# A change to a kernel

A Trainium2 kernel in raw Bass. Each change is traced through the code before it is run; then its result is given, and at the end why.

## The inputs

From the reference program:

~~~python
kernel_name = 'mk_decoder_postln_d1_seqx_r8_0944d7'
~~~

The reference program's inputs, by name, type and shape:

~~~text
x: float32 [4, 256, 256]
ctx_1024: float32 [4, 256, 128]
L0_attn_wq: float32 [256, 256]
L0_attn_bq: float32 [256]
L0_attn_wk: float32 [256, 256]
L0_attn_bk: float32 [256]
L0_attn_wv: float32 [256, 256]
L0_attn_bv: float32 [256]
L0_attn_wg: float32 [256, 256]
L0_attn_bg: float32 [256]
L0_attn_wo: float32 [256, 256]
L0_attn_bo: float32 [256]
L0_attn_gn_w: float32 [256]
L0_attn_gn_b: float32 [256]
L0_attn_gamma: float32 [16]
L0_xattn_in_proj_w: float32 [256, 128]
L0_xattn_conv_w: float32 [256, 4]
L0_xattn_conv_b: float32 [256]
L0_xattn_x_proj_w: float32 [40, 256]
L0_xattn_dt_proj_w: float32 [256, 8]
L0_xattn_dt_proj_b: float32 [256]
L0_xattn_A_log: float32 [256, 16]
L0_xattn_D: float32 [256]
L0_ffn_Wg: float32 [8, 256]
L0_ffn_W1: float32 [896, 256]
L0_ffn_W2: float32 [256, 896]
L0_ffn_W3: float32 [896, 256]
L0_ffn_A1: float32 [8, 32, 256]
L0_ffn_B1: float32 [8, 896, 32]
L0_ffn_A2: float32 [8, 32, 896]
L0_ffn_B2: float32 [8, 256, 32]
L0_ffn_A3: float32 [8, 32, 256]
L0_ffn_B3: float32 [8, 896, 32]
~~~

## The kernel

This version passes the check below. Parts that the changes do not touch are left out, as marked.

~~~python
import concourse.bass as bass
from concourse import mybir
from contextlib import ExitStack
B, S, H = 4, 256, 256
P = 128
NT, NH2 = S // P, H // P
HEADS, DH = 16, 16
GH = P // DH
DI, DS, DR, DC = 256, 16, 8, 4
E, R, F = 8, 32, 896
FM = F // P
EPS = 1e-5
NR = 2 * E + 2
# ... lines 14 to 22 stand in the diff
               ("dtb", 2), ("D", 2), ("alog", 2 * DS)):
    VEC[_n] = (_at, _at + _w)
    _at += _w
NVEC = _at
# ... lines 27 to 33 left out
BLOCK = F // 2
BLOCKS = len(SPLIT) * 2 * F // BLOCK
PER_W = 2 * F // BLOCK
FF_PIECES = [("W1",), ("W3",), ("B3",), ("A1", "A3"), ("A2",), ("W2",), ("B2",)]
PER = dict(
    x_in=16, xn_in=16, ctx_in=16, bc_out=16, b_in0=64, b_in1=64, c_in0=64, c_in1=64, y_out=16,
    conv_in=3, conv_step=6, conv_tanh=1, u_ready=1, dbl_ready=1, dt_parts=4, dt_exp=1, dt_log=1, dt_step=4,
    du_ready=1, decay_ready=2 * DS, drive_ready=UNITS, state_ready=UNITS, out_ready=UNITS,
    y_init=2, y_part=UNITS + 1, zT_ready=1,
    q_ready=2, qm_ready=2, qd_ready=1, k_ready=2, gate_lin=2, gate_tanh=1, gate_ready=1, v_ready=4, kd_ready=1,
    kv_ready=1, sc_ready=8, av_done=4, gn_step=12, gn_pow=1, ro_lin=2, ro_ready=1, xb_ready=1,
# ... lines 45 to 50 left out
)
# ... lines 52 to 58 stand in the diff
G_MEAN, G_VAR, G_OUT, G_Z = range(8, 12)
def order(b):
    return (FIRST, SECOND, LATER, LATER)[b]
# ... lines 62 to 64 left out
SPARES = [("V", 3), ("K", 3), ("G", 3), ("V", 2), ("K", 2), ("G", 2)]
# ... lines 66 to 72 left out
XF_BANK_LAST = [1, 0, 2, 0, 2, 2] + [(1, 0, 3, 4)[m % 4] for m, _ in MAIN]
# ... lines 74 to 84 stand in the diff
DOWNS_LAST = {9: (0,), 10: (1,), 11: (2,)}
# ... lines 86 to 95 left out
def decoder_layer(nc, x, xT, ctxT, vec, rows, gamma, wattn, wssm, wdt, wroute, wff, wsp, out):
# ... lines 97 to 100 left out
    AX = mybir.AxisListType
    with ExitStack() as ctx:
        def sb(name, *shape, dtype=f32):
# ... lines 104 to 110 stand in the diff
        bc_dram = nc.dram_tensor("bc_dram", (B, 2 * DS, S), f32, kind="Internal").ap()
        vec_sb = sb("vec_sb", P, NVEC)
        rows_sb = sb("rows_sb", P, 2, H)
        bv_row, bo_row = (rows_sb[:, i, :] for i in range(2))
        wattn_sb = sb("wattn_sb", P, 5, 2, H)
        wq, wk, wv, wg, wo = (wattn_sb[:, i] for i in range(5))
        wssm_sb = sb("wssm_sb", P, DI + 2 * (DR + 2 * DS))
        w_in = wssm_sb[:, 0:DI]
        w_xp = wssm_sb[:, DI:].rearrange("p (j r) -> p j r", j=2)
        wdt_sb = sb("wdt_sb", DR, DI)
        wroute_sb = sb("wroute_sb", P, 2, E)
# ... lines 122 to 127 left out
        def v_(name):
            a, b_ = VEC[name]
            return vec_sb[:, a:b_]
        wsplit = sb("wsplit", P, 2, len(SPLIT), 2, F, dtype=f32r)
        ident = sb("ident", P, P)
        headblk = sb("headblk", P, P)
        headavg = sb("headavg", P, P)
        bgh = sb("bgh", P, 2)
        cwh = sb("cwh", P, 2, DC)
        cbh = sb("cbh", P, 2)
# ... lines 138 to 144 stand in the diff
        xpad = sb("xpad", P, 2, S + DC - 1)
# ... lines 146 to 156 left out
        decay = sb("decay", P, 2, UN, S)
        bT = sb("bT", P, NT, DS)
        ring = sb("ring", P, RING, UN, S)
        dt_pos = ring[:, 3]
# ... lines 161 to 163 left out
        xT_sb = sb("xT_sb", P, 2, S)
# ... lines 165 to 167 left out
        parity = sb("parity", P, 2)
# ... lines 169 to 174 left out
        vpad = sb("vpad", P, NT, 2, H)
        kv = sb("kv", P, 2, P)
        sc = sb("sc", P, 2, 4, P)
        kd = sc[:, 0, 0:2].rearrange("p a i -> p (a i)")
        gst = sb("gst", P, 2, 6)
        gmv = sb("gmv", P, 2, 2)
        geps = sb("geps", P, 2, 2)
# ... lines 182 to 216 left out
        t1 = sb("t1", P, NT)
# ... lines 218 to 224 stand in the diff
        b3_raw = [ap.rearrange("p k t -> p (k t)") for ap in (keep[:], xsum[:], cv[:], u[:])]
# ... lines 226 to 246 left out
        gen = [ps(f"gen{i}", P, 512) for i in range(2)]
        xf = [ps(f"xf{i}", P, 2, S) for i in range(2)]
        a2p = [ps(f"a2p{i}", P, 2, S) for i in range(2)]
        ret = ps("ret", P, 2, S)
        acc = ps("acc", P, 2, S)
# ... lines 252 to 256 left out
        drives = [xf[0], xf[1], a2p[1]]
        dub = [brow[:, 0], brow[:, 1], crow[:, 0], crow[:, 1]]
# ... lines 259 to 266 stand in the diff
            sem[n] = ctx.enter_context(nc.semaphore(n))
        block = ctx.enter_context(nc.Block())
        def raw_block(w, c):
            return b3_raw[c][:, 0:BLOCK] if w == 3 else raw[w % 2][:, c * BLOCK:(c + 1) * BLOCK]
        def gen_at(b, i):
            return i % 2 if i < g_sc(b) + 8 else 0
# ... lines 273 to 280 left out
        def need(eng, name, b, n):
            value = (GEN_BASE[b] if name == "gen_filled" else b * PER[name]) + n
            if value > 0:
                eng.wait_ge(sem[name], value + (name in GIVEN))
# ... lines 285 to 294 left out
        def of(ap, b):
            return ap[b]
        def v3(ap, n):
            return ap.rearrange("p (t n) -> p t n", n=n)
        def batches(eng, first, stage):
            first(0, 1)
            for b in range(1, B):
                stage(b, b - 1, b + 1 if b + 1 < B else None)
# ... lines 303 to 336 stand in the diff
                            sp.wait_ge(sem["duT_filled"], 1)
                            sp.wait_ge(sem["bT_filled"], 1)
                            need(sp, "y_init", 0, 2)
                            for c in range(PER_W):
                                sp.dma_start(b3_raw[c][:, 0:BLOCK], wsp[3][:, c * BLOCK:(c + 1) * BLOCK]
                                             ).then_inc(sem["w_rawb"], 16)
# ... lines 343 to 346 left out
                        sp.dma_start(wff_sb[:, a:z], wff[:, a:z]).then_inc(sem["w_ff"], 16)
# ... lines 348 to 375 left out
            def spread(b):
                need(sp, "dbl_ready", b, 1)
                sp.dma_start(of(bc_dram, b), dbl[DR:, :]).then_inc(sem["bc_out"], 16)
                need(sp, "bc_out", b, 16)
                for c in range(DS // UN):
# ... lines 381 to 386 left out
                    sp.dma_start(crow[:, c % 2], of(bc_dram, b)[DS + c * UN:DS + (c + 1) * UN].partition_broadcast(P)
                                 ).then_inc(sem[f"c_in{c % 2}"], 16)
# ... lines 389 to 395 stand in the diff
                    spill()
                need(sp, "r1_ready", b - 1, 1)
                sp.dma_start(xn_sb[:], of(x, b)).then_inc(sem["xn_in"], 16)
# ... lines 399 to 401 left out
# ... lines 402 to 408 stand in the diff
# ... lines 409 to 414 left out
# ... lines 415 to 429 stand in the diff
            pool.memset(spread_raw, 0.0).then_inc(pc, 1)
            pool.wait_ge(pc, 8)
            pool.affine_select(out=blk, in_=blk, compare_op=ALU.is_ge, fill=0.0, base=DH - 1,
                               pattern=[[DH, GH], [0, DH]], channel_multiplier=-1).then_inc(pc, 1)
            pool.memset(vpad[:], 0.0).then_inc(pc, 1)
# ... lines 435 to 446 left out
            def drive_unit(b, i):
# ... lines 448 to 454 left out
                pool.tensor_tensor(ring[:, i % RING], du[:, j].unsqueeze(1).broadcast_to([P, UN, S]),
                                   brow[:, c % 2], ALU.mult).then_inc(sem["drive_ready"], 1)
            def times_c(b, i):
# ... lines 458 to 460 left out
# ... lines 461 to 466 stand in the diff
                pool.wait_ge(sem[name], at + c + 1)
                pool.tensor_tensor(wflat[:, 1, w, cs], raw_block(w, c), wflat[:, 0, w, cs], ALU.subtract
                                   ).then_inc(sem["w_low"], 1)
# ... lines 470 to 480 stand in the diff
                need(pool, ready, b, n)
                pool.tensor_tensor(dst[:], src[:], mhalf[:], ALU.pow).then_inc(sem[done], 1)
            def first_times_c(b, i):
# ... lines 484 to 488 left out
                pool.tensor_tensor(unit, unit, first_c[:, c * UN:(c + 1) * UN], ALU.mult).then_inc(sem["out_ready"], 1)
            def gated(b):
                need(pool, "ro_lin", b, 2)
# ... lines 492 to 499 stand in the diff
# ... lines 500 to 513 left out
                    pool.tensor_tensor(du[:], delta[:], u[:], ALU.mult).then_inc(sem["du_ready"], 1)
# ... lines 515 to 555 left out
            pool.wait_ge(pc, CONSTS)
# ... lines 557 to 566 stand in the diff
                    need(act, "dt_step", b, 4)
                to = decay_of(b, i)
                if b == 0 or i not in BANKED:
                    need(act, "state_ready", b, {9: 4, 12: 5, 14: 10}.get(i, max(i - 1, 0)) if b > 0 else max(i - 1, 0))
                elif i == BANKED[0]:
                    need(act, "sc_ready", b, 8)
                else:
                    need(act, "out_ready", b, max(k for k in BANKED if k < i) + 1)
                if b > 0 and i in BANKED:
                    act.activation(to[:, :, 0:1], mhalf[:].unsqueeze(2), ACT.Copy, scale=0.0)
                for n in range(UN):
                    s_ = c * UN + n
                    act.activation(to[:, n, 1:], delta[:, j, 1:], ACT.Exp, scale=nega[:, j, s_:s_ + 1]
                                   ).then_inc(sem["decay_ready"], 1)
            def bank(b, name):
                i = g_sc(b) + G_Z if name == "Z" else order(b).index(name)
                need(act, "gen_filled", b, i + 1)
                return v3(gen[gen_at(b, i)][:], S)
# ... lines 585 to 592 stand in the diff
                need(act, "conv_step", b, 6)
                act.activation(cth, cv[:], ACT.Tanh).then_inc(sem["conv_tanh"], 1)
            def queries(b):
                g = bank(b, "Q")
                need(act, "qd_ready", b, 0)
# ... lines 598 to 604 stand in the diff
                g = bank(b, "DBL")
                need(act, "bc_out", b, 0)
                act.activation(dbl[:], g[0:DR + 2 * DS, 0], ACT.Copy).then_inc(sem["dbl_ready"], 1)
            def positive(b, g):
                for j in range(2):
                    act.activation(dt_pos[:, j], g[:, j], ACT.Relu, bias=v_("dtb")[:, j:j + 1]).then_inc(sem["dt_parts"], 1)
            def softplus(b):
                softplus_exp(b)
                softplus_log(b)
            def softplus_exp(b):
# ... lines 615 to 622 stand in the diff
                need(act, "dt_exp", b, 1)
# ... lines 624 to 630 stand in the diff
                for t in range(2):
                    act.activation(glin[:, t], g[:, t], ACT.Identity, bias=bgh[:, t:t + 1], scale=0.5
                                   ).then_inc(sem["gate_lin"], 1)
# ... lines 634 to 654 left out
            def masked(b, t):
                if b > 0:
                    need(act, "gen_filled", b - 1, g_sc(b - 1) + 8)
                if b == 1 and t == 0:
                    act.wait_ge(sem["k_out"], 32)
                    act.wait_ge(sem["g_out"], 32)
                need(act, "q_ready", b, t + 1)
                for a in range(2):
                    last = act.activation(qm[:, t, a], q_sb[:, t], ACT.Copy, scale=parity[:, a:a + 1])
                last.then_inc(sem["qm_ready"], 1)
            def split_high(w, c):
                if c == 0:
                    if w == 3:
                        act.wait_ge(sem["w_rawb"], 16 * PER_W)
                    else:
                        act.wait_ge(sem["w_raw0"], 32)
                act.activation(wflat[:, 0, w, c * BLOCK:(c + 1) * BLOCK], raw_block(w, c), ACT.Copy
                               ).then_inc(sem["act_high"], 1)
            def fetch(w):
                act.wait_ge(sem["w_low"], PER_W)
                act.dma_start(raw[w % 2], wsp[w]).then_inc(sem[f"w_raw{w % 2}"], 16)
            def rates(b):
                act.wait_ge(sem["bT_filled"], 1)
                act.activation(bT[:], bT_ps[:, 0, 0:NT * DS].rearrange("p (t n) -> p t n", t=NT), ACT.Copy
                               ).then_inc(sem["bT_ready"], 1)
# ... lines 680 to 711 left out
            def z_input(b, r1):
                normed(b, r1, x1, "r1_shift", "x1_ready")
                need(act, "x1_ready", b, 2)
# ... lines 715 to 742 stand in the diff
# ... lines 743 to 760 left out
                act.wait_ge(sem["w_low"], 3 * PER_W)
# ... lines 762 to 802 left out
                act.wait_ge(sem["w_low"], BLOCKS - PER_W + 1)
                act.wait_ge(sem["dve_low"], PER_W - 1)
# ... lines 805 to 863 left out
        def _(pe):
            def mm(o, l, r, **kw):
                return pe.matmul(o, l, r, skip_group_check=True, **kw)
# ... lines 867 to 888 left out
            def gen_bank(b, name, n):
                i = order(b).index(name)
# ... lines 891 to 901 stand in the diff
                    need(pe, "sc_ready", 0, 8)
                    need(pe, "ro_lin", 0, 2 * s)
                elif SPARES[s - 2][0] == "K":
# ... lines 905 to 930 left out
                last.then_inc(sem["gen_filled"], 1)
# ... lines 932 to 936 left out
                last.then_inc(sem["gen_filled"], 1)
            def rates(b):
                need(pe, "u_ready", b, 1)
                for t in range(NT):
                    for j in range(2):
                        last = mm(bT_ps[:, 0, t * DS:(t + 1) * DS], u[:, j, t * P:(t + 1) * P], w_xp[:, j, DR:DR + DS],
                                  start=(j == 0), stop=(j == 1))
                last.then_inc(sem["bT_filled"], 1)
# ... lines 945 to 962 left out
            def step_size(b):
                g = gen_bank(b, "DT", S)
                need(pe, "dbl_ready", b, 1)
                for j in range(2):
# ... lines 967 to 977 stand in the diff
                for t in range(2):
# ... lines 979 to 992 stand in the diff
                              start=(first and t == 0), stop=last)
                return done
            def start_y(b, fb):
# ... lines 996 to 1001 stand in the diff
# ... lines 1002 to 1007 left out
            def base(fb, n):
# ... lines 1009 to 1015 stand in the diff
                    for t in range(2):
                        for i, (wp, xp) in enumerate(PARTS):
# ... lines 1018 to 1029 left out
                        pe.wait_ge(sem["act_high"], 2 * PER_W)
                        pe.wait_ge(sem["w_low"], BLOCKS - PER_W + 1)
                        pe.wait_ge(sem["dve_low"], PER_W - 1)
# ... lines 1033 to 1061 left out
            def scores(b, r):
                t = r // 2
                if r == 0:
                    keys_in(pe, b)
                need(pe, "qm_ready", b, t + 1)
                for k in range(2):
                    gen_free(b, g_sc(b) + 2 * r + k)
                for chunk in range(2):
                    cs = slice(chunk * P, (chunk + 1) * P)
                    for k in range(2):
                        i, w = 2 * r + k, 2 * (r % 2) + k
                        rows = slice(32 * w, 32 * w + 32)
                        done = mm(gen[gen_at(b, g_sc(b) + i)][:, chunk * S:(chunk + 1) * S].rearrange("p (a i) -> p a i", a=2),
                                  kT[rows, t, cs], qm[rows, t, :, cs], start=True, stop=True)
                        if chunk == 1:
                            done.then_inc(sem["gen_filled"], 1)
# ... lines 1078 to 1110 left out
                last.then_inc(sem["gen_filled"], 1)
# ... lines 1112 to 1115 left out
                   ).then_inc(sem["gen_filled"], 1)
# ... lines 1117 to 1119 left out
                mm(gen[gen_at(b, g_sc(b) + G_VAR)][:, 0:2], headavg[:], gsq[:], start=True, stop=True).then_inc(sem["gen_filled"], 1)
            def attention_out(b):
# ... lines 1122 to 1127 left out
                last.then_inc(sem["gen_filled"], 1)
            def expert_inputs(half, w):
                for t in range(2):
                    for k in range(2):
# ... lines 1132 to 1162 stand in the diff
                    else:
                        add_states(b, i - 1)
                    if i == 5:
                        group_mean(b)
# ... lines 1167 to 1172 stand in the diff
                    if i == 14:
# ... lines 1174 to 1192 left out
                pe.wait_ge(sem["w_route"], 16)
# ... lines 1194 to 1219 left out
                pe.wait_ge(sem["w_ff"], 16 * len(FFW))
# ... lines 1221 to 1315 left out
            batches(pe, first, stage)
# ... lines 1317 to 1339 stand in the diff
                    i = order(b).index(i)
                else:
                    i = g_sc(b) + i
# ... lines 1343 to 1356 stand in the diff
                dve.wait_ge(sem["spare_filled"], s + 1)
# ... lines 1358 to 1361 left out
                for t in range(NT):
                    for p_ in range(2):
                        dve.tensor_tensor(pairs(vpad[:, t, p_])[:, :, p_], pairs(spare_ps[s % 2][:, t])[:, :, p_],
                                          pairs(bv_row)[:, :, p_], ALU.add).then_inc(sem["spare_v_ready"], 1)
# ... lines 1366 to 1372 stand in the diff
                        dve.tensor_tensor(pairs(vpad[:, t, p_])[:, :, p_], pairs(g[:, t])[:, :, p_],
                                          pairs(bv_row)[:, :, p_], ALU.add).then_inc(sem["v_ready"], 1)
            def token_keys(b):
                g = bank(b, "KN", H)
# ... lines 1377 to 1385 stand in the diff
                need(dve, "dt_step", b, 1)
                dve.tensor_tensor(dt_w[:], dt_e, dt_w[:], ALU.subtract).then_inc(sem["dt_step"], 1)
            def step_sum(b):
                step_add(b)
                step_last(b)
            def step_add(b):
                need(dve, "dt_step", b, 2)
                need(dve, "dt_log", b, 1)
                dve.tensor_tensor(dt_w[:], dt_w[:], dt_ln[:], ALU.add).then_inc(sem["dt_step"], 1)
            def step_last(b):
                need(dve, "dt_step", b, 3)
# ... lines 1397 to 1404 stand in the diff
                dve.scalar_tensor_tensor(gate[:], gth[:], 1.0, glin_of(b)[:], ALU.add, ALU.mult).then_inc(sem["gate_ready"], 1)
# ... lines 1406 to 1423 left out
            def decayed(b, i):
                need(dve, "gen_filled", b, g_sc(b) + i + 1)
                need(dve, "av_done", b, i // 2)
                dve.tensor_tensor(sc[:, i % 2].rearrange("p (c a) i -> p c a i", c=2),
                                  gen[gen_at(b, g_sc(b) + i)][:].rearrange("p (c a i) -> p c a i", c=2, a=2),
                                  dmask[:, 2 * i:2 * i + 2].unsqueeze(1).broadcast_to([P, 2, 2, P]),
                                  ALU.mult).then_inc(sem["sc_ready"], 1)
# ... lines 1431 to 1464 left out
            def first_scan(b, i):
# ... lines 1466 to 1470 left out
                dve.tensor_tensor_scan(flat(ring[:, i % RING]), flat(decay[:, i % 2]), flat(drives[i % 3][:]), 0.0,
# ... lines 1472 to 1497 stand in the diff
# ... lines 1498 to 1544 left out
                dve.wait_ge(sem["w_low"], BLOCKS - PER_W + 1)
# ... lines 1546 to 1610 left out
            def split_high(w, c):
                if c == 0:
                    dve.wait_ge(sem[f"w_raw{w}"], 16)
                dve.tensor_copy(wflat[:, 0, w, c * BLOCK:(c + 1) * BLOCK], raw_block(w, c)
                                ).then_inc(sem[HIGH_SEM[w][0]], 1)
# ... lines 1616 to 1620 left out
                                  ).then_inc(sem["dve_low"], 1)
# ... lines 1622 to 1740 left out
def kernel(**inputs):
# ... lines 1742 to 1751 left out
    vecs = np.concatenate([cols(g(n)) for n in ("attn_bq", "attn_bk", "attn_bg", "attn_gn_w", "attn_gn_b", "xattn_conv_w",
                                                "xattn_conv_b", "xattn_dt_proj_b", "xattn_D", "xattn_A_log")], axis=1)
    rows = np.stack([g("attn_bv"), g("attn_bo")])
    wattn = np.concatenate([cols(g(n)) for n in ("attn_wq", "attn_wk", "attn_wv", "attn_wg", "attn_wo")], axis=1)
    wssm = np.concatenate([flatT(g("xattn_in_proj_w")), cols(flatT(g("xattn_x_proj_w")))], axis=1)
# ... lines 1757 to 1760 left out
    arrays = {
# ... lines 1762 to 1768 stand in the diff
# ... lines 1769 to 1775 left out
~~~

## The check

Each version is built for the chip and then run in the instruction-level simulator with its race detector on. The run must end, and the outputs must be finite and agree with the reference within bounds. A version can fail by a data race, a semaphore race, a deadlock, NaN or inf, wrong values, a read of memory that it has not written, or a refusal by the build. The simulator fills memory that was never written with NaN and refuses most reads of bytes that still belong to an earlier tile.

## Change 1, to the kernel above

~~~diff
--- before.py
+++ after.py
@@ -14,9 +14,9 @@
 UN = 2
 UNITS = 2 * DS // UN
 RING = 4
-SKEW = 16
-MASKS = 16 * (P // SKEW + 2)
 CONSTS = 18 + E
+EYE, PADDED, BLOCKED = 3, 2, 9
+MASKS = HEADS + 2
 VEC = {}
 _at = 0
 for _n, _w in (("bq", 2), ("bk", 2), ("bg", 2), ("gnw", 2), ("gnb", 2), ("cw", 2 * DC), ("cb", 2),
@@ -52,7 +52,8 @@
 GIVEN = ("xs_used", "xsum_ready", "r3_ready", "a2_ready", "xs_ready", "s_ready", "q3_ready", "y_out")
 READ = dict(IN=("conv_in", 3), Q=("q_ready", 2), K=("k_ready", 2), V=("v_ready", 4), DBL=("dbl_ready", 1),
             KN=("kd_ready", 1), DT=("dt_parts", 4), GATE=("gate_lin", 2), KV=("kv_ready", 1))
-FIRST = ("IN", "Q", "DBL", "DT", "K", "V", "KN", "GATE", "KV")
+FIRST = ("IN", "Q", "DBL", "DT", "KN")
+H_K, H_V, H_G, H_KV = range(1, 5)
 SECOND = ("IN", "Q", "DBL", "DT", "K", "V", "KN", "KV")
 LATER = ("IN", "Q", "DBL", "DT", "KN", "KV")
 GEN_END = [("sc_ready", i + 1) for i in range(8)] + [("gn_step", 6), ("gn_step", 9), ("r1_ready", 1), ("zT_ready", 1)]
@@ -74,11 +75,11 @@
 FILLED_LAST = (0, 1, 4, 5)
 def xf_bank(fb, i):
     return (XF_BANK_LAST if fb == B - 1 else XF_BANK)[i]
-HIGH_DVE = {1: (1, 0), 2: (1, 1), 3: (1, 2), 4: (1, 3)}
+HIGH_DVE = {2: (1, 0), 3: (1, 1), 4: (1, 2), 5: (1, 3)}
 HIGH_ACT = {5: (3, 0), 6: (3, 1), 7: (3, 2), 8: (3, 3), 9: (2, 0), 10: (2, 1), 11: (2, 2), 12: (2, 3)}
-LOW_POOL = {0: (0, 2), 1: (0, 3), 2: (1, 0), 3: (1, 1), 4: (1, 2), 5: (1, 3),
+LOW_POOL = {0: (0, 2), 1: (0, 3), 3: (1, 0), 4: (1, 1), 5: (1, 2), 6: (1, 3),
             8: (3, 0), 9: (3, 1), 10: (3, 2), 11: (3, 3), 12: (2, 0)}
-HIGH_SEM = {0: ("dve_high", 0), 1: ("dve_high", PER_W), 2: ("act_high", PER_W), 3: ("act_high", 0)}
+HIGH_SEM = {0: ("pool_high", 0), 1: ("dve_high", 0), 2: ("act_high", PER_W), 3: ("act_high", 0)}
 SCANS = [[], [0], [1], [2], [3, 4], [5, 6], [7], [8, 9], [10], [11, 12], [13, 14], [15], [], []]
 SUMS = [[], [], [], [0], [1, 2], [3, 4], [5], [6, 7], [8], [9, 10], [11], [12], [13, 14], [15]]
 DOWNS = {9: (0,), 10: (1, 2), 11: (3,), 12: (4,)}
@@ -104,7 +105,6 @@
             return ctx.enter_context(nc.sbuf_tensor(name, list(shape), dtype))
         def ps(name, *shape):
             return ctx.enter_context(nc.psum_tensor(name, list(shape), f32))
-        pow_dram = nc.dram_tensor("pow_dram", (HEADS, SKEW, 2 * P), f32, kind="Internal").ap()
         k_dram = nc.dram_tensor("k_dram", (2, P, 2, S), f32, kind="Internal").ap()
         g_dram = nc.dram_tensor("g_dram", (2, P, 2, S), f32, kind="Internal").ap()
         v_dram = nc.dram_tensor("v_dram", (2, P, NT, 2, H), f32, kind="Internal").ap()
@@ -138,7 +138,8 @@
         nega = sb("nega", P, 2, DS)
         slots8 = sb("slots8", P, E)
         mhalf = sb("mhalf", P, 2)
-        gamma_sb = sb("gamma_sb", HEADS, 1)
+        gamma_b = sb("gamma_b", P, HEADS)
+        gamma_c = sb("gamma_c", P, 2)
         dmask = sb("dmask", P, HEADS, P)
         qdec = sb("qdec", P, 2, P)
         ctx_sb = sb("ctx_sb", P, S)
@@ -218,7 +219,6 @@
         t2 = sb("t2", P, NT)
         top = sb("top", P, NT, 2)
         keep = sb("keep", P, NT, H)
-        powrow = keep[0:HEADS, 0]
         xsum = sb("xsum", P, 2, S)
         work = sb("work", P, 14 * S)
         raw = [work[:, i * 2 * F:(i + 1) * 2 * F] for i in range(2)]
@@ -259,8 +259,8 @@
         first_c = am[:].bitcast(f32).rearrange("p a k n t -> p (a k n) t")
         wflat = wsplit[:].rearrange("p q w t f -> p q w (t f)")
         sem = {n: ctx.enter_context(nc.semaphore(n)) for n in PER}
-        for n in ("w_vec", "w_rows", "w_gamma", "w_attn", "w_ssm", "w_dt", "w_route", "w_ff", "pow_out", "mask_in",
-                  "pool_const", "dve_const", "act_const", "pow_step", "spread_const", "w_raw0", "w_raw1", "w_rawb", "act_high", "dve_high", "w_low", "dve_low", "c_first0", "c_first1",
+        for n in ("w_vec", "w_rows", "w_gamma", "w_decay", "w_q", "w_k", "w_v", "w_g", "w_o", "w_ssm", "w_dt", "w_route", "w_ff", "eye_filled", "mask_ready", "head_filled", "pool_high",
+                  "pool_const", "dve_const", "act_const", "spread_const", "w_raw0", "w_raw1", "w_rawb", "act_high", "dve_high", "w_low", "dve_low", "c_first0", "c_first1",
                   "bT_filled", "bT_ready", "duT_filled", "dub_ready",
                   "gen_filled", "g1_filled", "x_spare2", "x_spare3", "spare_filled", "spare_k_ready", "spare_g_ready",
                   "spare_v_ready", "k_out", "g_out", "v_out", "k_back", "g_back", "v_back"):
@@ -303,34 +303,34 @@
             stage(None, B - 1, None)
         @block.sync
         def _(sp):
+            def attention_weight(i, name):
+                sp.dma_start(wattn_sb[:, i], wattn[:, i * 2 * H:(i + 1) * 2 * H].rearrange("p (k n) -> p k n", k=2)
+                             ).then_inc(sem[name], 16)
+            sp.dma_start(vec_sb[:], vec).then_inc(sem["w_vec"], 16)
+            sp.dma_start(wssm_sb[:], wssm).then_inc(sem["w_ssm"], 16)
+            attention_weight(0, "w_q")
+            sp.dma_start(xT_sb[:], xT[0]).then_inc(sem["x_in"], 16)
+            attention_weight(1, "w_k")
+            attention_weight(2, "w_v")
+            sp.dma_start(wdt_sb[:], wdt).then_inc(sem["w_dt"], 16)
             for name in GIVEN:
                 sp.sem_inc(sem[name], 1)
-            sp.dma_start(vec_sb[:], vec).then_inc(sem["w_vec"], 16)
-            sp.dma_start(ctx_sb[:], ctxT[0]).then_inc(sem["ctx_in"], 16)
-            sp.dma_start(wssm_sb[:], wssm).then_inc(sem["w_ssm"], 16)
-            sp.dma_start(gamma_sb[:], gamma).then_inc(sem["w_gamma"], 16)
-            sp.dma_start(wdt_sb[:], wdt).then_inc(sem["w_dt"], 16)
-            sp.dma_start(xT_sb[:], xT[0]).then_inc(sem["x_in"], 16)
-            sp.dma_start(wattn_sb[:], wattn).then_inc(sem["w_attn"], 16)
             sp.dma_start(rows_sb[:], rows.partition_broadcast(P)).then_inc(sem["w_rows"], 16)
+            attention_weight(3, "w_g")
             sp.dma_start(xn_sb[:], x[0]).then_inc(sem["xn_in"], 16)
-            sp.wait_ge(sem["pow_step"], 9)
-            sp.dma_start(pow_dram, powrow.unsqueeze(1).broadcast_to([HEADS, SKEW, 2 * P])).then_inc(sem["pow_out"], 16)
-            def masks():
-                sp.wait_ge(sem["pow_out"], 16)
-                for k in range(0, P, SKEW):
-                    sp.dma_start(dmask[k:k + SKEW],
-                                 bass.AP(tensor=pow_dram.tensor, offset=P - 1 - k,
-                                         ap=[[2 * P - 1, SKEW], [2 * P * SKEW, HEADS], [1, P]])).then_inc(sem["mask_in"], 16)
-                for t in range(2):
-                    sp.dma_start(qdec[:, t], bass.AP(tensor=pow_dram.tensor, offset=t * GH * 2 * P * SKEW + P,
-                                                     ap=[[2 * P * SKEW, GH], [2 * P, DH], [1, P]])).then_inc(sem["mask_in"], 16)
-                sp.dma_start(wroute_sb[:], wroute).then_inc(sem["w_route"], 16)
+            attention_weight(4, "w_o")
+            sp.dma_start(wroute_sb[:], wroute).then_inc(sem["w_route"], 16)
+            def first_rows():
+                need(sp, "bc_out", 0, 16)
+                for k, (s0, s1) in enumerate(((0, 2 * UN), (2 * UN, DS))):
+                    sp.dma_start(first_c[:, s0:s1], of(bc_dram, 0)[DS + s0:DS + s1].partition_broadcast(P)
+                                 ).then_inc(sem[f"c_first{k}"], 16)
             def feed_forward_weights(piece):
                 for name in FF_PIECES[piece]:
                     if name in SPLIT:
                         i = SPLIT.index(name)
                         if i == 1:
+                            first_rows()
                             sp.wait_ge(sem["spread_const"], 1)
                         if i == 3:
                             sp.wait_ge(sem["c_first0"], 16)
@@ -389,7 +389,10 @@
             def reload(b):
                 need(sp, "gen_filled", b - 1, order(b - 1).index("IN") + 1)
                 sp.dma_start(ctx_sb[:], of(ctxT, b)).then_inc(sem["ctx_in"], 16)
-                need(sp, "gen_filled", b - 1, order(b - 1).index(("GATE", "V", "Q")[b - 1]) + 1)
+                if b == 1:
+                    sp.wait_ge(sem["head_filled"], H_G)
+                else:
+                    need(sp, "gen_filled", b - 1, order(b - 1).index((None, "V", "Q")[b - 1]) + 1)
                 sp.dma_start(xT_sb[:], of(xT, b)).then_inc(sem["x_in"], 16)
                 if b == 1:
                     spare_inputs()
@@ -402,7 +405,6 @@
             def store(fb):
                 need(sp, "y_ready", fb, 2)
                 sp.dma_start(of(out, fb), yo[:]).then_inc(sem["y_out"], 16)
-            masks()
             for piece in range(len(FF_PIECES)):
                 feed_forward_weights(piece)
             reload(1)
@@ -415,15 +417,15 @@
         @block.gpsimd
         def _(pool):
             pc = sem["pool_const"]
-            pool.memset(powrow, 0.0).then_inc(sem["pow_step"], 1)
+            pool.memset(ident[:], 0.0).then_inc(pc, 1)
             pool.memset(xpad[:], 0.0).then_inc(pc, 1)
-            pool.memset(ident[:], 0.0).then_inc(pc, 1)
+            pool.wait_ge(pc, 1)
+            pool.affine_select(out=ident[:], in_=ident[:], compare_op=ALU.not_equal, fill=1.0, base=0,
+                               pattern=[[-1, P]], channel_multiplier=1).then_inc(pc, 1)
             pool.memset(headblk[:], 1.0).then_inc(pc, 1)
             pool.memset(mhalf[:], -0.5).then_inc(pc, 1)
             pool.memset(decay[:], 0.0).then_inc(pc, 1)
-            pool.wait_ge(pc, 5)
-            pool.affine_select(out=ident[:], in_=ident[:], compare_op=ALU.not_equal, fill=1.0, base=0,
-                               pattern=[[-1, P]], channel_multiplier=1).then_inc(pc, 1)
+            pool.wait_ge(pc, 4)
             blk = headblk[:].rearrange("p (g r) -> p g r", r=DH)
             pool.affine_select(out=blk, in_=blk, compare_op=ALU.is_ge, fill=0.0, base=0,
                                pattern=[[-DH, GH], [0, DH]], channel_multiplier=1).then_inc(pc, 1)
@@ -461,6 +463,10 @@
                 need(pool, "out_ready", b, i)
                 unit = ring[:, i % RING]
                 pool.tensor_tensor(unit, unit, crow[:, c % 2], ALU.mult).then_inc(sem["out_ready"], 1)
+            def split_high(c):
+                if c == 0:
+                    pool.wait_ge(sem["w_raw0"], 16)
+                pool.tensor_copy(wflat[:, 0, 0, c * BLOCK:(c + 1) * BLOCK], raw_block(0, c)).then_inc(sem["pool_high"], 1)
             def split_low(w, c):
                 cs = slice(c * BLOCK, (c + 1) * BLOCK)
                 name, at = HIGH_SEM[w]
@@ -470,11 +476,12 @@
             def decayed_queries(b):
                 need(pool, "q_ready", b, 2)
                 if b == 0:
-                    pool.wait_ge(sem["mask_in"], MASKS)
-                    pool.wait_ge(sem["w_rows"], 16)
+                    pool.wait_ge(sem["mask_ready"], MASKS)
                 pool.tensor_tensor(qd[:], q_sb[:, :, P:], qdec[:], ALU.mult).then_inc(sem["qd_ready"], 1)
             def bias(b):
                 need(pool, "xn_in", b, 16)
+                if b == 0:
+                    pool.wait_ge(sem["w_rows"], 16)
                 pool.tensor_tensor(xb[:], xn_sb[:], bo_row.unsqueeze(1).broadcast_to([P, NT, H]), ALU.add
                                    ).then_inc(sem["xb_ready"], 1)
             def root(b, src, dst, ready, n, done):
@@ -492,8 +499,14 @@
                 need(pool, "gate_ready", b, 1)
                 pool.tensor_tensor(ro[:], rlin[:], gate[:], ALU.mult).then_inc(sem["ro_ready"], 1)
             def first(b, nb):
+                need(pool, "u_ready", b, 1)
+                bias(b)
+                split_high(0)
+                split_high(1)
                 decayed_queries(b)
-                bias(b)
+                need(pool, "du_ready", b, 1)
+                split_high(2)
+                split_high(3)
                 split_low(0, 0)
                 split_low(0, 1)
                 for i in range(UNITS):
@@ -557,10 +570,15 @@
             batches(pool, first, stage)
         @block.scalar
         def _(act):
+            act.dma_start(gamma_b[:], gamma.partition_broadcast(P)).then_inc(sem["w_gamma"], 16)
+            act.dma_start(ctx_sb[:], ctxT[0]).then_inc(sem["ctx_in"], 16)
+            for t in range(2):
+                act.dma_start(gamma_c[:, t:t + 1], bass.AP(tensor=gamma.tensor, offset=t * GH, ap=[[1, GH], [0, DH], [1, 1]])
+                              ).then_inc(sem["w_decay"], 16)
             act.wait_ge(sem["w_vec"], 16)
             act.activation(nega[:], v_("alog").rearrange("p (j n) -> p j n", j=2), ACT.Exp).then_inc(sem["act_const"], 1)
             act.wait_ge(sem["dve_const"], 3)
-            act.wait_ge(sem["pool_const"], 1)
+            act.wait_ge(sem["pool_const"], PADDED)
             def decays(b, i):
                 j, c = i % 2, i // 2
                 if i == 0:
@@ -585,8 +603,9 @@
             def conv_input(b):
                 g = bank(b, "IN")
                 need(act, "drive_ready", b, 0)
-                act.activation(xpad[:, :, DC - 1:], g, ACT.Copy).then_inc(sem["conv_in"], 1)
                 for j in range(2):
+                    if j == 1:
+                        act.activation(xpad[:, :, DC - 1:], g, ACT.Copy).then_inc(sem["conv_in"], 1)
                     act.activation(cv[:, j], g[:, j], ACT.Identity, bias=cbh[:, j:j + 1],
                                    scale=cwh[:, j, DC - 1:DC]).then_inc(sem["conv_in"], 1)
             def conv_tanh(b):
@@ -598,7 +617,11 @@
                 for t in range(2):
                     act.activation(q_sb[:, t], g[:, t], ACT.Identity, bias=v_("bq")[:, t:t + 1]).then_inc(sem["q_ready"], 1)
             def keys(b):
-                g = bank(b, "K")
+                if b == 0:
+                    act.wait_ge(sem["head_filled"], H_K)
+                    g = xf[1]
+                else:
+                    g = bank(b, "K")
                 for t in range(2):
                     act.activation(kT[:, t], g[:, t], ACT.Identity, bias=v_("bk")[:, t:t + 1]).then_inc(sem["k_ready"], 1)
             def low_rank(b):
@@ -615,8 +638,6 @@
                 g = bank(b, "DT")
                 for j in range(2):
                     act.activation(dt_abs[:, j], g[:, j], ACT.Abs, bias=v_("dtb")[:, j:j + 1]).then_inc(sem["dt_parts"], 1)
-                if b == 0:
-                    positive(b, g)
                 need(act, "dt_parts", b, 2)
                 act.activation(dt_e, dt_abs[:], ACT.Exp, scale=-1.0).then_inc(sem["dt_exp"], 1)
             def softplus_log(b):
@@ -624,7 +645,8 @@
                 act.activation(dt_ln[:], dt_e, ACT.Ln, bias=1.0).then_inc(sem["dt_log"], 1)
             def gate_linear(b):
                 if b == 0:
-                    g = bank(b, "GATE")
+                    act.wait_ge(sem["head_filled"], H_G)
+                    g = acc
                 else:
                     g = ret
                     act.wait_ge(sem["g1_filled"], 1)
@@ -715,28 +737,24 @@
                 act.activation(zth[:], x1[:], ACT.Tanh, scale=0.5).then_inc(sem["z_tanh"], 1)
             def first(b, nb):
                 conv_input(b)
+                queries(b)
+                act.wait_ge(sem["dve_const"], 5)
+                masked(b, 0)
                 conv_tanh(b)
-                queries(b)
+                masked(b, 1)
+                keys(b)
                 low_rank(b)
                 need(act, "dbl_ready", b, 1)
                 act.dma_start(of(bc_dram, b), dbl[DR:, :]).then_inc(sem["bc_out"], 16)
+                softplus(b)
                 rates(b)
-                softplus(b)
-                keys(b)
                 act.wait_ge(sem["pool_const"], CONSTS)
                 act.activation(spreadw[:].rearrange("q i p -> q (i p)"), spread_raw, ACT.Copy).then_inc(sem["spread_const"], 1)
                 act.activation(le[:, 0, 0:2], mhalf[:], ACT.Exp).then_inc(sem["act_const"], 1)
-                need(act, "bc_out", b, 16)
-                for k, (s0, s1) in enumerate(((0, 2 * UN), (2 * UN, DS))):
-                    act.dma_start(first_c[:, s0:s1], of(bc_dram, b)[DS + s0:DS + s1].partition_broadcast(P)
-                                  ).then_inc(sem[f"c_first{k}"], 16)
-                act.wait_ge(sem["dve_const"], 5)
+                decays(b, 0)
                 drive_columns(b, 0)
-                decays(b, 0)
+                decays(b, 1)
                 gate_linear(b)
-                masked(b, 0)
-                decays(b, 1)
-                masked(b, 1)
                 drive_columns(b, 1)
                 decays(b, 2)
                 start_y(b)
@@ -891,11 +909,12 @@
                 gen_free(b, i)
                 return v3(gen[gen_at(b, i)][:], n)
             def project(b, name, w):
-                g = gen_bank(b, name, S)
+                project_to(gen_bank(b, name, S), w).then_inc(sem["gen_filled"], 1)
+            def project_to(g, w):
                 for t in range(2):
                     for k in range(2):
                         last = mm(g[:, t], w[:, k, t * P:(t + 1) * P], xT_sb[:, k], start=(k == 0), stop=(k == 1))
-                last.then_inc(sem["gen_filled"], 1)
+                return last
             def spare(s):
                 kind, b = SPARES[s]
                 if s < 2:
@@ -967,11 +986,12 @@
                     last = mm(g[:, j], wdt_sb[:, j * P:(j + 1) * P], dbl[0:DR, :], start=True, stop=True)
                 last.then_inc(sem["gen_filled"], 1)
             def token_values(b):
-                g = gen_bank(b, "V", H)
+                values_to(gen_bank(b, "V", H)).then_inc(sem["gen_filled"], 1)
+            def values_to(g):
                 for t in range(NT):
                     for k in range(2):
                         last = mm(g[:, t], xT_sb[:, k, t * P:(t + 1) * P], wv[:, k], start=(k == 0), stop=(k == 1))
-                last.then_inc(sem["gen_filled"], 1)
+                return last
             def token_keys(b):
                 g = gen_bank(b, "KN", H)
                 keys_in(pe, b)
@@ -979,14 +999,18 @@
                     last = pe.transpose(g[:, 0, t * P:(t + 1) * P], kT[:, t, 0:P], ident[:])
                 last.then_inc(sem["gen_filled"], 1)
             def chunk_state(b):
-                g = gen_bank(b, "KV", P)
+                if b == 0:
+                    need(pe, "k_ready", b, 2)
+                    g, filled = xf[1], "head_filled"
+                else:
+                    g, filled = gen_bank(b, "KV", P), "gen_filled"
                 need(pe, "kd_ready", b, 1)
                 values_in(pe, b)
                 for t in range(2):
                     for p_ in range(2):
-                        last = mm(g[:, t], kd[:, t * P:(t + 1) * P], vpad[:, 0, p_, t * P:(t + 1) * P],
+                        last = mm(g[:, t, 0:P], kd[:, t * P:(t + 1) * P], vpad[:, 0, p_, t * P:(t + 1) * P],
                                   start=(p_ == 0), stop=(p_ == 1))
-                last.then_inc(sem["gen_filled"], 1)
+                last.then_inc(sem[filled], 1)
             def flip_add(cols, src, first, last):
                 for t in range(NT):
                     done = mm(acc[:, t, cols], src[:, t * P:(t + 1) * P], ident[:], is_transpose=True,
@@ -996,6 +1020,8 @@
                 need(pe, "y_init", b, 2)
                 if fb is not None:
                     need(pe, "aml_ready", fb, 4)
+                else:
+                    need(pe, "gate_lin", b, 2)
                 for j in range(2):
                     last = flip_add(slice(j * P, (j + 1) * P), yT[:, j], j == 0, False)
                 last.then_inc(sem["y_part"], 1)
@@ -1009,7 +1035,8 @@
                 m, k = MAIN[n]
                 xf_free(fb, X_MAIN + n)
                 if n == 0:
-                    pe.wait_ge(sem["dve_high"], 2 * PER_W)
+                    pe.wait_ge(sem["pool_high"], PER_W)
+                    pe.wait_ge(sem["dve_high"], PER_W)
                     pe.wait_ge(sem["w_low"], 2 * PER_W)
                     need(pe, "xl_ready", fb, 1)
                 for half in range(2):
@@ -1132,31 +1159,38 @@
                         last = mm(a2p[half][:, t], w[:, k, t * P:(t + 1) * P], x2T[:, k], start=(k == 0), stop=(k == 1))
                 last.then_inc(sem["a_filled"], 1)
             def first(b, nb):
+                pe.wait_ge(sem["pool_const"], EYE)
+                pe.transpose(xf[0][:, 0, 0:P], ident[:], ident[:]).then_inc(sem["eye_filled"], 1)
                 pe.wait_ge(sem["w_ssm"], 16)
                 context(b)
-                pe.wait_ge(sem["w_attn"], 16)
+                pe.wait_ge(sem["w_q"], 16)
                 need(pe, "x_in", b, 16)
                 project(b, "Q", wq)
+                pe.wait_ge(sem["w_k"], 16)
+                project_to(xf[1], wk).then_inc(sem["head_filled"], 1)
+                pe.wait_ge(sem["w_v"], 16)
+                values_to(ret).then_inc(sem["head_filled"], 1)
                 low_rank(b)
-                rates(b)
                 pe.wait_ge(sem["w_dt"], 16)
                 step_size(b)
-                project(b, "K", wk)
-                token_values(b)
-                pe.wait_ge(sem["pool_const"], CONSTS)
+                rates(b)
                 token_keys(b)
-                project(b, "GATE", wg)
+                scores(b, 0)
+                pe.wait_ge(sem["w_g"], 16)
+                project_to(acc, wg).then_inc(sem["head_filled"], 1)
+                chunk_state(b)
                 flip_inputs(b)
+                pe.wait_ge(sem["mask_ready"], MASKS)
                 drive(b, 0)
+                need(pe, "kv_ready", b, 1)
                 drive(b, 1)
-                chunk_state(b)
                 for i in range(UNITS):
                     if i > 0 and i + 2 < UNITS:
                         drive(b, i + 2)
-                    if 1 <= i <= 4:
-                        values(b, i - 1)
                     if i < 4:
-                        scores(b, i)
+                        values(b, i)
+                    if i < 3:
+                        scores(b, i + 1)
                     if i == 0:
                         drive(b, 2)
                         start_y(b, None)
@@ -1167,6 +1201,7 @@
                     if i == 6:
                         group_var(b)
                     if i == 9:
+                        pe.wait_ge(sem["w_o"], 16)
                         attention_out(b)
                     if i in SPARE_STEP:
                         spare(SPARE_STEP[i])
@@ -1317,23 +1352,28 @@
         @block.vector
         def _(dve):
             dc = sem["dve_const"]
-            dve.wait_ge(sem["w_gamma"], 16)
-            dve.wait_ge(sem["pow_step"], 1)
-            one = P - 1
-            dve.memset(powrow[:, one:one + 1], 1.0)
-            dve.tensor_copy(powrow[:, one + 1:one + 2], gamma_sb[:]).then_inc(sem["pow_step"], 1)
-            known = 1
-            while known < P:
-                dve.wait_ge(sem["pow_step"], 2 + known.bit_length() - 1)
-                dve.tensor_scalar(powrow[:, one + 1 + known:one + 1 + 2 * known], powrow[:, one + 1:one + 1 + known],
-                                  powrow[:, one + known:one + known + 1], None, ALU.mult).then_inc(sem["pow_step"], 1)
-                known *= 2
             dve.wait_ge(sem["w_vec"], 16)
             dve.tensor_scalar(bgh[:], v_("bg"), 0.5, None, ALU.mult).then_inc(dc, 1)
             dve.tensor_scalar(cwh[:].rearrange("p j k -> p (j k)"), v_("cw"), 0.5, None, ALU.mult).then_inc(dc, 1)
             dve.tensor_scalar(cbh[:], v_("cb"), 0.5, None, ALU.mult).then_inc(dc, 1)
+            def masks(h0, h1):
+                for h in range(h0, h1):
+                    dve.tensor_tensor_scan(dmask[:, h], gamma_b[:, h:h + 1].broadcast_to([P, P]), xf[0][:, 0, 0:P], 0.0,
+                                           ALU.mult, ALU.add).then_inc(sem["mask_ready"], 1)
+            def query_decays():
+                dve.wait_ge(sem["w_decay"], 32)
+                for t in range(2):
+                    dve.tensor_tensor_scan(qdec[:, t], gamma_c[:, t:t + 1].broadcast_to([P, P]), decay[:, 0, 0, 0:P], 1.0,
+                                           ALU.mult, ALU.add).then_inc(sem["mask_ready"], 1)
+            dve.wait_ge(sem["w_gamma"], 16)
+            dve.wait_ge(sem["eye_filled"], 1)
+            masks(0, 6)
             dve.wait_ge(sem["act_const"], 1)
             dve.tensor_scalar(nega[:], nega[:], -1.0, None, ALU.mult).then_inc(dc, 1)
+            dve.wait_ge(sem["pool_const"], BLOCKED)
+            dve.tensor_reduce(parity[:], headblk[:].rearrange("p (w a d) -> p a d w", a=2, d=DH)[:, :, 0], AX.X, ALU.add
+                              ).then_inc(dc, 1)
+            masks(6, 8)
             dve.wait_ge(dc, 4)
             def bank(b, i, n):
                 if isinstance(i, str):
@@ -1343,14 +1383,17 @@
                 need(dve, "gen_filled", b, i + 1)
                 return v3(gen[gen_at(b, i)][:], n)
             def conv(b):
-                need(dve, "conv_in", b, 3)
                 for k in range(DC - 1):
                     for j in range(2):
                         i = 2 * k + j
+                        if k == 0:
+                            need(dve, "conv_in", b, 2 + j)
                         if i >= 2:
                             need(dve, "conv_step", b, i - 1)
                         dve.scalar_tensor_tensor(cv[:, j], xpad[:, j, k:k + S], cwh[:, j, k:k + 1], cv[:, j],
                                                  ALU.mult, ALU.add).then_inc(sem["conv_step"], 1)
+                if b == 0:
+                    masks(8, 10)
                 need(dve, "conv_tanh", b, 1)
                 dve.scalar_tensor_tensor(u[:], cth, 1.0, cv[:], ALU.add, ALU.mult).then_inc(sem["u_ready"], 1)
             def spare_values(s):
@@ -1366,7 +1409,11 @@
             def token_values(b):
                 if b == 1:
                     dve.wait_ge(sem["v_out"], 32)
-                g = bank(b, "V", H)
+                if b == 0:
+                    dve.wait_ge(sem["head_filled"], H_V)
+                    g = ret
+                else:
+                    g = bank(b, "V", H)
                 pairs = lambda ap: ap.rearrange("p (w a d) -> p w a d", a=2, d=DH)
                 for t in range(NT):
                     for p_ in range(2):
@@ -1377,9 +1424,12 @@
                 heads = lambda ap: ap.rearrange("p (h d) -> p h d", d=DH)
                 dve.tensor_tensor(heads(kd), heads(g[:, 0]), dmask[:, :, P - 1:P].broadcast_to([P, HEADS, DH]), ALU.mult
                                   ).then_inc(sem["kd_ready"], 1)
-            def step_size(b):
-                step_small(b)
-                step_sum(b)
+            def positive(b):
+                need(dve, "gen_filled", b, order(b).index("DT") + 1)
+                g = v3(gen[gen_at(b, order(b).index("DT"))][:], S)
+                for j in range(2):
+                    dve.tensor_scalar(dt_pos[:, j], g[:, j], v_("dtb")[:, j:j + 1], 0.0, ALU.add, ALU.max
+                                      ).then_inc(sem["dt_parts"], 1)
             def step_small(b):
                 need(dve, "dt_exp", b, 1)
                 dve.tensor_scalar(dt_w[:], dt_e, 1.0, -1.0, ALU.add, ALU.add).then_inc(sem["dt_step"], 1)
@@ -1397,8 +1447,12 @@
                 need(dve, "dt_parts", b, 4)
                 dve.tensor_tensor(delta[:], dt_w[:], dt_pos[:], ALU.add).then_inc(sem["dt_step"], 1)
             def chunk_state(b):
-                g = bank(b, "KV", P)
-                dve.tensor_tensor(kv[:], g[:, 0:2], headblk[:].unsqueeze(1).broadcast_to([P, 2, P]), ALU.mult
+                if b == 0:
+                    dve.wait_ge(sem["head_filled"], H_KV)
+                    g = xf[1][:, :, 0:P]
+                else:
+                    g = bank(b, "KV", P)[:, 0:2]
+                dve.tensor_tensor(kv[:], g, headblk[:].unsqueeze(1).broadcast_to([P, 2, P]), ALU.mult
                                   ).then_inc(sem["kv_ready"], 1)
             def gate_silu(b):
                 need(dve, "gate_tanh", b, 1)
@@ -1472,26 +1526,26 @@
                                        ALU.mult, ALU.add).then_inc(sem["state_ready"], 1)
             def first(b, nb):
                 conv(b)
+                masks(10, HEADS)
+                dve.wait_ge(sem["mask_ready"], HEADS)
+                token_keys(b)
+                positive(b)
                 step_small(b)
                 dve.wait_ge(sem["w_rows"], 16)
                 dve.wait_ge(sem["pool_const"], CONSTS)
-                dve.tensor_reduce(parity[:], headblk[:].rearrange("p (w a d) -> p a d w", a=2, d=DH)[:, :, 0], AX.X, ALU.add
-                                  ).then_inc(dc, 1)
                 token_values(b)
                 step_sum(b)
                 need(dve, "dt_step", b, 4)
                 dve.tensor_tensor(du[:], delta[:], u[:], ALU.mult).then_inc(sem["du_ready"], 1)
-                dve.wait_ge(sem["mask_in"], MASKS)
-                token_keys(b)
-                for c in range(PER_W):
-                    split_high(0, c)
+                query_decays()
+                chunk_state(b)
+                decayed(b, 0)
+                decayed(b, 1)
                 for i in range(UNITS):
                     first_scan(b, i)
-                    if i == 0:
-                        chunk_state(b)
-                    if 1 <= i <= 4:
-                        decayed(b, 2 * i - 2)
-                        decayed(b, 2 * i - 1)
+                    if i < 3:
+                        decayed(b, 2 * i + 2)
+                        decayed(b, 2 * i + 3)
                     if i == 5:
                         group_stats(b)
                     if i == 6:
@@ -1762,7 +1816,7 @@
         "x": x.reshape(B, NT, P, H).transpose(0, 2, 1, 3),
         "xT": x.transpose(0, 2, 1).reshape(B, 2, P, S).transpose(0, 2, 1, 3),
         "ctxT": a["ctx_1024"].transpose(0, 2, 1),
-        "vec": vecs, "rows": rows, "gamma": g("attn_gamma").reshape(HEADS, 1), "wattn": wattn, "wssm": wssm,
+        "vec": vecs, "rows": rows, "gamma": g("attn_gamma").reshape(HEADS), "wattn": wattn, "wssm": wssm,
         "wdt": flatT(g("xattn_dt_proj_w")), "wroute": cols(flatT(g("ffn_Wg"))), "wff": wff,
         "wsp": np.stack([cols(m) for m in (flatT(g("ffn_W1")), flatT(g("ffn_W3")), lora(g("ffn_B1")), lora(g("ffn_B3")))]),
     }
~~~

### Trace

1. Hunks in order.
- Constants: SKEW goes; EYE=3, PADDED=2, BLOCKED=9, MASKS=18.
- FIRST shrinks to IN, Q, DBL, DT, KN. K, V, GATE and KV of batch 0 move to `head_filled`, in xf[1], ret, acc and xf[1].
- The splitting tables shift one unit; matrix 0's high part moves to Pool under `pool_high`.
- pow_dram, powrow and gamma_sb go; gamma_b and gamma_c arrive. Semaphores are renamed, and the attention weights split into five DMAs.
- SP: load order, `first_rows`, and reload(1) waiting on H_G.
- Pool: constant order, split_high, order of first().
- ACT: three small loads, order inside conv_input, K and gate sources, `positive` leaves, order of first().
- PE: eye transpose into xf[0], project_to, values_to, chunk_state in xf[1], start_y waiting on gate_lin, new order.
- DVE: masks by scan, qdec by scan, parity moved, `positive` on DVE, new order.
- Host: gamma becomes a vector.

2. Do the masks have the old values? `tensor_tensor_scan(dmask[:, h], gamma..., xf[0][:, 0, 0:P], 0.0, mult, add)` gives state = gamma*state + I[p,i]: 0 for i<p, 1 at i=p, gamma^(i-p) after. The old row read powrow[127-p+i], the same number. qdec starts from 1.0 and adds zeros: gamma at i=0, gamma^128 at i=127. The old offset P gave gamma^(i+1), so the values agree if the added operand is really zero.

3. Pool count: ident 1, xpad 2, eye 3, headblk 4, mhalf 5, decay 6, first blk select 7, spread_raw 8, second select 9, vpad 10. `wait_ge(pc, 1)` covers ident, `wait_ge(pc, 4)` covers headblk, and `wait_ge(pc, 8)` covers select 7. EYE, PADDED and BLOCKED name the right steps. The visible total is unchanged from before, so CONSTS keeps its count.

4. dve_const: bgh 1, cwh 2, cbh 3, nega 4, parity 5. ACT waits 3 before cwh and cbh are used and 5 before masked(0,0) reads parity. All five increments come from one FIFO engine, so the numbers identify their instructions.

5. Convolution: ACT now makes cv0 (1), xpad (2), cv1 (3). DVE waits `2 + j` at k=0: 2 before reading xpad and cv0, 3 before cv1. That closes it.

6. xf[0] and xf[1]. PE writes the eye after EYE; DVE reads it in masks 0 to 15. Before drive(0,0) PE waits `mask_ready` 18, which includes all 16 scans. In xf[1], K is released by k_ready 2 inside chunk_state, and KV is released by kv_ready before drive(0,1). acc is released by gate_lin 2 in start_y. ret holds V; DVE's v_ready adds precede its sc_ready writes, and the values products follow those. The bodies of flip_inputs and drive are partly left out.

7. Deadlock? scores(0,0) uses gen indexes 5 and 6, which need dt_parts 4 and kd_ready. DVE makes kd_ready from KN, then dt_parts from DT, both filled earlier by PE. ACT makes masked(0,0) before softplus. chunk_state on PE needs kd_ready and v_ready, with no wait back on PE beyond V. No cycle appears in the printed lines.

8. `positive` on DVE. It waits only `need(dve, "gen_filled", b, order(b).index("DT") + 1)` and reads the DT bank gen[1]. ACT's softplus_exp also waits that fill and reads the same bank with two Abs activations. What orders the two? DVE earlier waits for KN filled; PE's KN needs dbl_ready and k_ready, both made by ACT before softplus. No wait on Abs stands on that path. The two engines may therefore access one bank in all quadrants together. The Trainium skill's PSUM page counts even read against read by two engines as a collision.

9. The same move mixes dt_parts. ACT's `need(act, "dt_parts", b, 2)` is meant for its own two Abs results. DVE now adds two unordered increments to the same semaphore, so the wait at 2 can be met by DVE's pair while dt_abs is still being written. Before, all four increments came from ACT. This is an ambiguous wait, and its consequence is an unordered read of dt_abs by the Exp.

10. query_decays: who owns `decay[:, 0, 0, 0:P]` at that time? Pool zeroes it as constant 6, covered by DVE's CONSTS wait. DVE then runs step_sum (dt_step reaches 4), du, and the two qdec scans reading those 128 columns. ACT's decays(0,0) waits `need(act, "dt_step", b, 4)`, and for b=0, i=0 the state_ready need has value 0 and emits nothing. Its first activation writes `to[:, n, 1:]` with n=0. first_scan reads `decay[:, i % 2]`, so batch 0 unit 0 is decay[:,0] and the write covers columns 1 to 255 of decay[:,0,0].

11. Is some other ACT wait later than the scans? From softplus to decays(0,0) ACT waits dt_exp, bT_filled, pool_const CONSTS and dt_step 4. None follows mask_ready. bT_filled comes from PE rates, which needs only u_ready plus what PE did before it. PE's `mask_ready` wait comes later and feeds drive, which ACT does not need here. So both engines are released by the same dt_step 4: DVE still has du to compute before scanning, while ACT may already be storing exponentials. Nothing orders the read against the write, and qdec would take nonzero addends.

12. Remaining places. gamma_c reads gamma[t*8+g] for 16 partitions each, and both loads add up to w_decay 32. bc_out is waited for by SP in first_rows before the c_first loads. spread_raw and the left-out buffers cannot be followed. HIGH_SEM[0] points to pool_high with Pool as its sole incrementer, and base waits pool_high 4 and dve_high 4, which matches four pieces each. The new operands are SBUF or PSUM on DVE with at most one PSUM input, so they are legal.

13. Weighing. Met earliest is the unordered pair around DT: the shared bank gen[1], together with the mixed dt_parts count, which could instead be reported as a semaphore race. Behind it stands a plain unordered read and write of decay[:,0,0,1:128] between DVE's query_decays and ACT's decays(0,0), with both sides released by the same semaphore value. Two of the three findings are conflicting accesses, so the forecast is a data race, with a semaphore race as the nearest alternative.

Verdict before the run: it fails with a data race (chance of passing: 7 in 100).

### Result

The version failed with a data race.

~~~text
PsumBankConflict: PSUM bank conflict (core 0): DVE READ(gen1) and the earlier Activation READ(gen1) both use PSUM bank 1, partitions 0-31, and nothing orders them: the earlier instruction is Activation instruction #21 and engine DVE is only synchronized with Activation instructions through #18.
Prior Instruction I-859 : ACT Activation out=[dt.float32@yT_set+256:[[512, 128], [1, 256]]] in=[dt.float32@gen1_set+256:[[512, 128], [1, 256]], dt.float32@vec_sb_set+21:[[56, 128], [1, 1]], 1, 0] func=ActivationFunctionType.Abs  update:S[dt_parts]++1
Current Instruction I-4232 : DVE TensorScalarPtr wait:S[gen_filled]>=4 out=[dt.float32@ring_set+1536:[[2048, 128], [1, 256]]] in=[dt.float32@gen1_set:[[512, 128], [1, 256]], dt.float32@vec_sb_set+20:[[56, 128], [1, 1]], 0] op0=AluOpType.add reverse0=False op1=AluOpType.max reverse1=False apply_transpose=False is_tensor_scalar_addr=False is_scalar_tensor_tensor=False is_tensor_tensor_scan=False negate_second_output=False  update:S[dt_parts]++1
Prior Instruction Traceback:
  File 
~~~

## Trying a fix

Step 8 found it: DVE's `positive` (`gen_filled`>=4) reads gen1 unordered with Activation #21, the Abs for j=1; DVE knows Activation only through #18. The traceback is cut. A DVE wait for `dt_parts` 2 cures steps 8 and 9; an ACT wait for `MASKS` cures steps 10 and 11.

~~~diff
--- before.py
+++ after.py
@@ -752,4 +752,5 @@
                 act.activation(spreadw[:].rearrange("q i p -> q (i p)"), spread_raw, ACT.Copy).then_inc(sem["spread_const"], 1)
                 act.activation(le[:, 0, 0:2], mhalf[:], ACT.Exp).then_inc(sem["act_const"], 1)
+                act.wait_ge(sem["mask_ready"], MASKS)
                 decays(b, 0)
                 drive_columns(b, 0)
@@ -1427,4 +1428,5 @@
             def positive(b):
                 need(dve, "gen_filled", b, order(b).index("DT") + 1)
+                need(dve, "dt_parts", b, 2)
                 g = v3(gen[gen_at(b, order(b).index("DT"))][:], S)
                 for j in range(2):
~~~

DVE now reads gen1 after both Abs, and its `dt_parts` increments follow the two that ACT counts. `MASKS` puts both `qdec` scans before the first write of `decay`. Neither wait closes a printed cycle: the Abs need only PE's DT, and the scans need `dt_log`, V, constants and `w_decay`, all independent of `decays`. No count or space changes. The remaining risk is the bank behind the left-out `bT_ps` and the buffers that moved work may share. Chance of passing: 77 in 100.

The patched version passed the check.

The run confirms the patch on the build and simulator only, not on a chip. It cures the gen1 fault. No run tested the `MASKS` hunk alone, so its need is not proven, and it rests on the left-out `decay_of`. It gives up overlap between ACT's first `decays` and DVE's `du` and scans. The forecast's "the Abs need only PE's DT" is false: ACT's queue first waits for `dve_const` 5 and `conv_step` 6, among others. Its "first write of `decay`" is false as written: Pool's memset writes `decay` earlier, and the wait puts the scans before ACT's first write.

## Why change 1 failed

The deciding rule, given by the message and by the Trainium skill's PSUM page, is that two engines may not access one bank and quadrant unordered, two reads included. In the passing kernel ACT called `positive(b, g)` itself, so one FIFO engine made all these reads. That page records error 1004 and wrong data for overlapping ScalarE and VectorE reads, so a chip is exposed to harm when the reads overlap; not run there.

The trace in hindsight. The forecast before the first run was right. Step 8 decided it.

Step 1 is false in "three small loads": ACT issues four `dma_start` calls, for gamma_b, ctx_sb and gamma_c twice. It is also false in "splitting tables shift one unit": all four HIGH_DVE entries shift, but only four LOW_POOL entries do, and HIGH_ACT is unchanged.

The runs settle the step 8 conflict. The step 9 wait and the step 10 and 11 overlap on decay were not reported; the patched version orders both. Steps 10 and 11 leaned on `decay_of`, left out. Steps 6 and 7 rested partly on left-out bodies; step 6 calls `flip_inputs` and `drive` partly left out, but no line of either body is printed. Step 7's "no wait back on PE beyond V" is too narrow: `kd_ready` waits for PE's KN fill, and DVE's `positive`, which runs before `token_values`, waits for the DT fill. PE issues both fills before `chunk_state`, so they add no cycle. Step 11's list of ACT waits omits softplus's own waits on `gen_filled` and on `dt_parts` 2, neither of which follows the qdec scans. Its "None follows `mask_ready`" holds only for the counts 17 and 18, the two `qdec` scans: `dt_step` 4 does come after the sixteen mask scans, which DVE waits for earlier.

To carry over. When one reader of a PSUM bank moves to another engine, check that semaphore waits order it against the other engine's accesses to the same bank and quadrants, even if all only read. Check too whether a semaphore both engines now increment can satisfy a wait meant for one engine's results.
